# A change to a kernel

A Trainium2 kernel in raw Bass for eight cores. Each change is traced through the code before it is run; then its result is given, and at the end why.

## The inputs

From the reference program:

~~~python
kernel_name = 'mk_prb_d1_jaxref_1024_55f674'
~~~

The reference program's inputs, by name, type and shape, before any split over the cores:

~~~text
L0_attn_inputs: float32 [4, 8192, 1024]
L0_attn_W1: float32 [1024, 2048]
L0_attn_b1: float32 [2048]
L0_attn_W2: float32 [1024, 1024]
L0_attn_b2: float32 [1024]
L0_attn_conv_shared_weight: float32 [16, 15]
L0_ffn_w1: float32 [4096, 1024]
L0_ffn_conv_w: float32 [4096, 1, 3]
L0_ffn_conv_b: float32 [4096]
L0_ffn_w2: float32 [1024, 4096]
~~~

## The kernel

This version passes the check below.

~~~python
import numpy as np
import ml_dtypes
from contextlib import ExitStack
import concourse.bass as bass
import concourse.mybir as mybir
from concourse.bass_utils import run_bass_kernel_spmd
F32 = mybir.dt.float32
BF16 = mybir.dt.bfloat16
FP8 = mybir.dt.float8e4
I32 = mybir.dt.int32
Alu = mybir.AluOpType
Act = mybir.ActivationFunctionType
AX = mybir.AxisListType
D = 1024
E2 = 2048
HID = 4096
KC = 8
NH = 16
NK = 15
CORE_T = 4096
PADL = 128
HALO = 128
IN_T = PADL + CORE_T + HALO
NT = 33
NO = 32
NX = 4
TW = 142
MAGIC = 12582912.0
RSQ = 1597463007.0
WIN = 256
NW = 16
HC = 32
STEPS = NW * HC
FW = 8 + WIN + 8
LAG = 14
C_MX, C_S2 = 6, 8
RND0 = 12
NU = 64
SLOTS = 4
MU_STEP = 5
QU_STEP = 4
QU_FROM = 15
def bg_units(p):
    if 0 <= p and p * MU_STEP < NU:
        return [("mu", u) for u in range(p * MU_STEP, min(NU, (p + 1) * MU_STEP))]
    if p >= QU_FROM and (p - QU_FROM) * QU_STEP < NU:
        i = (p - QU_FROM) * QU_STEP
        return [("qu", u) for u in range(i, min(NU, i + QU_STEP))]
    return []
def build_nc():
    nc = bass.Bass("TRN2", target_bir_lowering=False)
    ap = lambda name, shape, dt, kind: nc.dram_tensor(name, shape, dt, kind=kind).ap()
    x_h = ap("xin", [IN_T, D], F32, "ExternalInput")
    W1_h = ap("W1", [D, E2], F32, "ExternalInput")
    b1_h = ap("b1r", [128, 512], F32, "ExternalInput")
    W2_h = ap("W2", [D, D], F32, "ExternalInput")
    b2b_h = ap("b2b", [128, D], F32, "ExternalInput")
    csw_h = ap("cswr", [128, NH * NK], F32, "ExternalInput")
    w1T_h = ap("fw1t", [D, HID], F32, "ExternalInput")
    cw_h = ap("fcw", [128, HC * 3], F32, "ExternalInput")
    cb_h = ap("fcb", [128, HC], F32, "ExternalInput")
    w2T_h = ap("fw2t", [HID, D], F32, "ExternalInput")
    idb_h = ap("identb", [128, 128], BF16, "ExternalInput")
    out_h = ap("out", [CORE_T, D], F32, "ExternalOutput")
    scr_n = ap("scr_n", [NT + 1, 128, D], BF16, "Internal")
    scr_r = ap("scr_r", [CORE_T, D], F32, "Internal")
    scr_T = ap("scr_T", [NH, 143 * 128], BF16, "Internal")
    ctx = ExitStack()
    ps = lambda name, shape, dt: ctx.enter_context(nc.psum_tensor(name, shape, dt))
    sem = lambda name: ctx.enter_context(nc.semaphore(name))
    sbk = lambda c, name, shape, dt=F32: c.enter_context(nc.sbuf_tensor(name, shape, dt))
    sb = lambda name, shape, dt=F32: sbk(ctx, name, shape, dt)
    q1 = sb("q1", [128, KC * HID], FP8)
    q2 = sb("q2", [128, HC * D], FP8)
    idb = sb("idb", [128, 128], BF16)
    idf = sb("idf", [128, 128])
    cwc = sb("cw_c", [128, HC * 3])
    cbc = sb("cb_c", [128, HC])
    qsum = sb("qsum", [128, 2 * 64])
    qsc = sb("qsc", [128, 8])
    rsp = sb("rsp", [128, 6], BF16)
    rspt = sb("rspt", [128, 4])
    onesb = sb("onesb", [128, 128], BF16)
    nTw = sb("nTw", [128, 2 * KC * FW], BF16)
    ca = ExitStack()
    sa = lambda name, shape, dt=F32: sbk(ca, name, shape, dt)
    W1s = sa("W1s", [128, KC * E2], BF16)
    xn = sa("xn", [128, D])
    xnT = sa("xnT", [128, 2 * D], BF16)
    xnb = sa("xnb", [128, D], BF16)
    nbf = sa("nbf", [128, D], BF16)
    nT = sa("nT", [128, 2 * D], BF16)
    sg = sa("sg", [128, 2 * 512])
    stg = sa("stg", [128, SLOTS * D])
    W2s = sa("W2s", [128, KC * D], BF16)
    convT = sa("convT", [128, KC * WIN], BF16)
    xglu = sa("xglu", [128, 5 * D], BF16)
    Tz = sa("Tz", [128, NH * TW], BF16)
    b2b = sa("b2b_c", [128, D])
    xr = sa("xr", [128, NX * D])
    rt = sa("rt", [128, 2 * D])
    brow = sa("brow", [128, 512], BF16)
    bsel = sa("bsel", [128, 4 * 128], BF16)
    lnc = sa("lnc", [128, 2 * 24])
    ca.close()
    cf = ExitStack()
    sf = lambda name, shape, dt=F32: sbk(cf, name, shape, dt)
    tapA = sf("tapA", [128, 3 * WIN])
    y4 = sf("y4", [128, 2 * 4 * WIN])
    ab4 = sf("ab4", [128, 2 * 4 * WIN])
    mx = sf("mx", [128, 4 * WIN])
    mf = sf("mf", [128, WIN])
    srow = sf("srow", [128, WIN])
    s2b = sf("s2b", [128, 2 * WIN])
    fcol = sf("fcol", [128, 16])
    h2a = sf("h2a", [128, HC * WIN])
    h2b = sf("h2b", [128, HC * WIN])
    n2T = sf("n2T", [128, 2 * HC * 128], BF16)
    qt = sf("qt", [128, 2 * D])
    ro = sf("ro", [128, 2 * D])
    cf.close()
    h2 = [h2a, h2b]
    bk = [ps(f"bk{i}", [128, 512], F32) for i in range(6)]
    bT = ps("bT", [128, 1024], BF16)
    bC = ps("bC", [128, 512], F32)
    bTf = bT[:].bitcast(F32)
    q1f = q1[:].bitcast(F32)
    q2f = q2[:].bitcast(F32)
    land = [q1f[:, i * D:(i + 1) * D] for i in range(8)] + [q2f[:, i * D:(i + 1) * D] for i in range(8)]
    fex = rt[:, 0:240]
    fmx = rt[:, 240:256]
    bcol = rt[:, 256:260]
    b1f = rt[:, D:D + 512]
    b1m = rt[:, D + 512:2 * D]
    zero = convT[:, 0:1144]
    f15 = convT[:, 1144:1144 + NH * NK]
    f1bank = [bk[0], bk[1], bk[2]]
    f2bank = [(bk[3], bk[4]), (bk[5], bTf)]
    d_c = sem("d_const")
    d_cw = sem("d_cw_consts")
    d_z = sem("d_zeros")
    d_t1 = sem("d_filter_stored")
    d_t2 = sem("d_toeplitz")
    d_w1 = [[sem(f"d_W1_{s}_{i}") for i in range(KC)] for s in range(2)]
    d_w2 = [sem(f"d_W2_{i}") for i in range(KC)]
    d_x = [sem(f"d_x{i}") for i in range(NX)]
    d_r = [sem("d_r0"), sem("d_r1")]
    d_n = [sem("d_n0"), sem("d_n1")]
    d_bg = [sem(f"d_stage{i}") for i in range(SLOTS)]
    d_nw = [sem("d_win0"), sem("d_win1")]
    d_rl = [sem("d_resid0"), sem("d_resid1")]
    d_xa = [sem("d_x_added0"), sem("d_x_added1")]
    d_o = [sem("d_out0"), sem("d_out1")]
    p_set = sem("p_memsets")
    p_rs = sem("p_rstd")
    p_ch = sem("p_chain")
    p_q = sem("p_h_scaled")
    a_exp = sem("a_exp")
    a_w1 = sem("a_W1_cast")
    a_w2 = sem("a_W2_cast")
    a_xb = sem("a_xn_bf16")
    a_xT = sem("a_xnT")
    a_sg = [sem("a_gate0"), sem("a_gate1")]
    a_cT = sem("a_convT")
    a_abs = sem("a_abs_sum")
    a_t = sem("a_w_scaled")
    a_q = sem("a_w_ternary")
    a_A = sem("a_tap_mid")
    a_h = sem("a_silu")
    a_ab = sem("a_abs_h")
    a_s2 = sem("a_s2b")
    v_ch = sem("v_chain")
    v_fs = sem("v_filter_shifted")
    v_f = sem("v_filter")
    v_br = sem("v_bias_rows")
    v_w1 = sem("v_W1_cast")
    v_bn = sem("v_stats")
    v_xn = sem("v_xn")
    v_n = sem("v_n_bf16")
    v_nT = sem("v_nT")
    v_gl = [sem("v_glu0"), sem("v_glu1")]
    v_r = sem("v_attn")
    v_cl = sem("v_w_clipped")
    v_sp = sem("v_scale_split")
    v_qs = sem("v_scales")
    v_B = sem("v_tap_left")
    v_Y = sem("v_taps")
    v_m = sem("v_running_max")
    v_fo = sem("v_max_folded")
    v_sr = sem("v_scale_rows")
    v_q = sem("v_h_rounded")
    v_o = sem("v_out")
    t_x = sem("t_xnT")
    t_n = sem("t_nT")
    t_w = [sem("t_W1_set0"), sem("t_W1_set1")]
    t_cv = sem("t_conv")
    t_o = sem("t_W2")
    t_sc = sem("t_scale_sum")
    t_f1 = sem("t_ffn1")
    t_mx = sem("t_maxT")
    t_s2 = sem("t_scaleT")
    t_f2 = sem("t_ffn2")
    xs = lambda p: xr[:, (p % NX) * D:(p % NX + 1) * D]
    xv = lambda t: t.rearrange("p (k c) -> p k c", k=KC)
    def conv_use(p, u):
        return 4 * ((p - 3) // 2) + u + 1
    def is_conv(p):
        return p % 2 == 1 and 3 <= p <= 33
    def is_w2(p):
        return p % 2 == 0 and 4 <= p <= 34
    def sp_n(e, p):
        e.wait_ge(v_nT, p + 1)
        e.dma_start(out=scr_n[p + 1], in_=nT[:, (p % 2) * D:(p % 2 + 1) * D]).then_inc(d_n[p % 2], 16)
    def sp_r(e, t):
        e.wait_ge(v_r, 2 * t + 2)
        e.dma_start(out=scr_r[t * 128:(t + 1) * 128, :], in_=rt[:, (t % 2) * D:(t % 2 + 1) * D]).then_inc(d_r[t % 2], 16)
    def sp_x(e, p):
        if p >= NX:
            e.wait_ge(v_xn, p - NX + 1)
        e.dma_start(out=xs(p), in_=x_h[PADL + 128 * p:PADL + 128 * (p + 1), :]).then_inc(d_x[p % NX], 16)
    def w1_load(e, s, kc):
        e.dma_start(out=land[s * KC + kc].rearrange("p (h c) -> p h c", h=2),
                    in_=W1_h[kc * 128:(kc + 1) * 128, :].rearrange("p (h c) -> p h c", h=2)[:, :, s * 512:(s + 1) * 512]
                    ).then_inc(d_w1[s][kc], 16)
    def sp_win(e, w):
        if w >= 2:
            e.wait_ge(t_f1, HC * (w - 1))
        nw = nTw[:, (w % 2) * KC * FW:(w % 2 + 1) * KC * FW].rearrange("p (k c) -> p k c", k=KC)
        for i in range(2):
            e.dma_start(out=nw[:, :, 8 + 128 * i:136 + 128 * i], in_=xv(scr_n[2 * w + 1 + i])).then_inc(d_nw[w % 2], 16)
        e.dma_start(out=nw[:, :, 0:8], in_=xv(scr_n[2 * w])[:, :, 120:128]).then_inc(d_nw[w % 2], 16)
        e.dma_start(out=nw[:, :, 264:272], in_=xv(scr_n[2 * w + 3])[:, :, 0:8]).then_inc(d_nw[w % 2], 16)
    def sp_resid(e, t):
        if t >= 2:
            e.wait_ge(d_o[t % 2], 16 * (t // 2))
        o = (t % 2) * D
        e.dma_start(out=ro[:, o:o + D], in_=scr_r[t * 128:(t + 1) * 128, :]).then_inc(d_rl[t % 2], 16)
    def sp_out(e, t):
        e.wait_ge(v_o, 2 * t + 2)
        e.dma_start(out=out_h[t * 128:(t + 1) * 128, :], in_=ro[:, (t % 2) * D:(t % 2 + 1) * D]).then_inc(d_o[t % 2], 16)
    def sp(e):
        sp_x(e, 0)
        for kc in range(0, KC, 2):
            w1_load(e, 0, kc)
        sp_x(e, 1)
        for kc in range(0, KC, 2):
            w1_load(e, 1, kc)
        sp_x(e, 2)
        e.wait_ge(p_set, 2)
        flat = scr_T.rearrange("h c -> (h c)").rearrange("(p c) -> p c", p=128)
        e.dma_start(out=flat[:, 0:1144], in_=zero).then_inc(d_z, 16)
        e.dma_start(out=flat[:, 1144:2288], in_=zero).then_inc(d_z, 16)
        e.dma_start(out=scr_n[0], in_=zero[:, 0:D]).then_inc(d_z, 16)
        sp_x(e, 3)
        for kc in range(KC):
            if kc % 2 == 0:
                e.wait_ge(v_w1, kc // 2 + 1)
            else:
                e.wait_ge(a_w1, kc // 2 + 1)
            e.dma_start(out=land[kc], in_=W2_h[kc * 128:(kc + 1) * 128, :]).then_inc(d_w2[kc], 16)
        e.wait_ge(d_z, 48)
        e.wait_ge(v_f, 1)
        e.dma_start(out=scr_T.rearrange("h (t c) -> t h c", c=143)[:, :, 0:NK],
                    in_=f15.rearrange("p (h c) -> p h c", h=NH)).then_inc(d_t1, 16)
        sp_n(e, 0)
        for p in range(0, 33):
            if p == 1:
                e.wait_ge(d_t1, 16)
                e.dma_start(out=Tz[:].rearrange("p (h c) -> p h c", h=NH),
                            in_=scr_T[:, 0:TW * 128].rearrange("h (t c) -> t h c", c=TW)).then_inc(d_t2, 16)
            if is_w2(p - 1):
                sp_r(e, p - 4)
            if p + 4 < NT:
                sp_x(e, p + 4)
            if p + 1 < NT:
                sp_n(e, p + 1)
            if is_w2(p):
                sp_r(e, p - 4)
        e.wait_ge(d_n[0], 16 * 17)
        e.wait_ge(d_n[1], 16 * 16)
        sp_win(e, 0)
        sp_win(e, 1)
        sp_r(e, 29)
        sp_r(e, 30)
        sp_r(e, 31)
        e.wait_ge(d_r[0], 16 * 16)
        e.wait_ge(d_r[1], 16 * 16)
        sp_resid(e, 0)
        sp_resid(e, 1)
        for t in range(NO):
            if t % 2 == 0 and t // 2 + 2 < NW:
                sp_win(e, t // 2 + 2)
            sp_out(e, t)
            if t + 2 < NO:
                sp_resid(e, t + 2)
        e.wait_ge(d_o[0], 16 * 16)
        e.wait_ge(d_o[1], 16 * 16)
    def pool_rstd(e, p):
        c = (p % 2) * 24
        v, y, t = lnc[:, c + 14:c + 15], lnc[:, c + 15:c + 16], lnc[:, c + 16:c + 17]
        yi = y.bitcast(I32)
        e.wait_ge(v_bn, p + 1)
        base = 10 * p
        e.tensor_scalar(yi, v.bitcast(I32), -0.5, RSQ, Alu.mult, Alu.add).then_inc(p_ch, 1)
        for it in range(3):
            e.wait_ge(p_ch, base + 3 * it + 1)
            e.tensor_scalar(t, y, y, v, Alu.mult, Alu.mult).then_inc(p_ch, 1)
            e.wait_ge(p_ch, base + 3 * it + 2)
            e.tensor_scalar(t, t, -0.5, 1.5, Alu.mult, Alu.add).then_inc(p_ch, 1)
            e.wait_ge(p_ch, base + 3 * it + 3)
            e.tensor_tensor(y, y, t, Alu.mult).then_inc(p_ch, 1)
        e.wait_ge(p_ch, base + 10)
        e.nop().then_inc(p_rs, 1)
    def pool_xr(e, t):
        e.wait_ge(d_rl[t % 2], 16 * (t // 2 + 1))
        o = (t % 2) * D
        e.dma_start(out=ro[:, o:o + D], in_=x_h[PADL + t * 128:PADL + (t + 1) * 128, :],
                    accum_op=Alu.add).then_inc(d_xa[t % 2], 16)
    def pool(e):
        e.dma_start(out=fex, in_=csw_h[:]).then_inc(d_c, 16)
        e.dma_start(out=idb[:], in_=idb_h[:]).then_inc(d_c, 16)
        e.dma_start(out=b1f, in_=b1_h[:]).then_inc(d_c, 16)
        e.memset(onesb[:], 1.0).then_inc(p_set, 1)
        e.memset(zero, 0.0).then_inc(p_set, 1)
        pool_rstd(e, 0)
        pool_rstd(e, 1)
        e.dma_start(out=b2b[:], in_=b2b_h[:]).then_inc(d_cw, 16)
        e.dma_start(out=cwc[:], in_=cw_h[:]).then_inc(d_cw, 16)
        e.dma_start(out=cbc[:], in_=cb_h[:]).then_inc(d_cw, 16)
        for p in range(2, NT):
            pool_rstd(e, p)
        e.wait_ge(v_r, 64)
        e.wait_ge(d_r[0], 16 * 16)
        e.wait_ge(d_r[1], 16 * 16)
        for w in range(NW):
            e.wait_ge(a_s2, w + 1)
            for c in range(8):
                ch8 = 8 * w + c
                t, hq = c // 4, c % 4
                if ch8 >= 2:
                    e.wait_ge(v_q, ch8 - 1)
                hin = h2[w % 2][:, hq * 8 * WIN:(hq + 1) * 8 * WIN].rearrange("p (h c) -> p h c", h=8)
                sv = s2b[:, (w % 2) * WIN + t * 128:(w % 2) * WIN + (t + 1) * 128]
                e.tensor_tensor(qt[:, (ch8 % 2) * D:(ch8 % 2 + 1) * D].rearrange("p (h c) -> p h c", h=8),
                                hin[:, :, t * 128:(t + 1) * 128], sv[:, None, :].to_broadcast([128, 8, 128]),
                                Alu.mult).then_inc(p_q, 1)
                if hq == 2:
                    pool_xr(e, 2 * w + t)
    def pe_tx(e, p):
        e.wait_ge(a_xb, p + 1)
        if p:
            e.wait_ge(v_nT, p)
        for kc in range(KC):
            i = e.transpose(bT[:, kc * 128:(kc + 1) * 128], xnb[:, kc * 128:(kc + 1) * 128], idb[:])
        i.then_inc(t_x, 1)
    def pe_tn(e, p):
        e.wait_ge(v_n, p + 1)
        e.wait_ge(a_xT, p + 1)
        for kc in range(KC):
            i = e.transpose(bT[:, kc * 128:(kc + 1) * 128], nbf[:, kc * 128:(kc + 1) * 128], idb[:])
        i.then_inc(t_n, 1)
    def w1_cast_wait(e, s, kc):
        if kc % 2 == 0:
            e.wait_ge(v_w1, 4 * s + kc // 2 + 1)
        else:
            e.wait_ge(a_w1, 4 * s + kc // 2 + 1)
    def pe_w1(e, p, s, ks):
        g, a = bk[2 * s], bk[2 * s + 1]
        xT = xnT[:, (p % 2) * D:(p % 2 + 1) * D]
        for kc in ks:
            if kc == 0:
                e.wait_ge(a_xT, p + 1)
                if p:
                    e.wait_ge(v_gl[s], p)
            if p == 0 and s == 0:
                w1_cast_wait(e, 0, kc)
            if p == 0 and s == 1:
                w1_cast_wait(e, 1, kc)
            lhs = xT[:, kc * 128:(kc + 1) * 128]
            w = W1s[:, kc * E2:(kc + 1) * E2]
            e.matmul(g[:, 0:512], lhs, w[:, D + 512 * s:D + 512 * s + 512], start=(kc == 0), stop=False)
            e.matmul(a[:, 0:512], lhs, w[:, 512 * s:512 * s + 512], start=(kc == 0), stop=False)
        if ks[-1] == KC - 1:
            if p == 0 and s == 0:
                e.wait_ge(v_br, 1)
            e.matmul(g[:, 0:512], bsel[:, (2 + s) * 128:(3 + s) * 128], brow[:], start=False, stop=True)
            e.matmul(a[:, 0:512], bsel[:, s * 128:(s + 1) * 128], brow[:], start=False, stop=True).then_inc(t_w[s], 1)
    def pe_conv(e, p, u):
        G = (p - 3) // 2
        n = conv_use(p, u)
        if n > 1:
            e.wait_ge(a_cT, n - 1)
        e.wait_ge(v_gl[u // 2], min(2 * G + 3, NT))
        if n == 1:
            e.wait_ge(d_t2, 16)
        for cc in range(2):
            for hp in range(2):
                h = 4 * u + 2 * cc + hp
                for j, (tau, lo, hi, o) in enumerate(((2 * G, 7, 142, 0), (2 * G + 1, 0, 135, 121),
                                                      (2 * G + 2, 0, 7, 249), (2 * G - 1, 135, 142, 0))):
                    if tau < 0:
                        continue
                    i = e.matmul(bC[hp * 64:(hp + 1) * 64, cc * 256 + o:cc * 256 + o + hi - lo],
                                 xglu[:, (tau % 5) * D + h * 64:(tau % 5) * D + (h + 1) * 64],
                                 Tz[:, h * TW + lo:h * TW + hi],
                                 start=(cc == 0 and j == 0), stop=True, skip_group_check=True)
        i.then_inc(t_cv, 1)
    def pe_w2(e, t):
        G = t // 2
        e.wait_ge(a_cT, 4 * G + 4)
        if t:
            e.wait_ge(v_r, 2 * t)
        for j in range(KC):
            if t == 0:
                e.wait_ge(a_w2, j + 1)
            lhs = convT[:, j * WIN + (t % 2) * 128:j * WIN + (t % 2 + 1) * 128]
            e.matmul(bk[4][:, 0:512], lhs, W2s[:, j * D:j * D + 512], start=(j == 0), stop=(j == KC - 1))
            i = e.matmul(bk[5][:, 0:512], lhs, W2s[:, j * D + 512:(j + 1) * D], start=(j == 0), stop=(j == KC - 1))
        i.then_inc(t_o, 1)
    def pe_f1(e, k):
        w, hc = k // HC, k % HC
        bank = f1bank[k % 3]
        if hc == 0:
            e.wait_ge(d_nw[w % 2], 64 * (w // 2 + 1))
        if k == 0:
            e.wait_ge(a_q, NU)
            e.wait_ge(v_gl[0], NT)
            e.wait_ge(a_sg[1], NT)
        if k >= 3:
            e.wait_ge(v_Y, k - 2)
        for kc in range(KC):
            o = ((w % 2) * KC + kc) * FW + 7
            i = e.matmul(bank[:, 0:258], q1[:, kc * HID + hc * 128:kc * HID + (hc + 1) * 128],
                         nTw[:, o:o + 258], start=(kc == 0), stop=(kc == KC - 1))
        i.then_inc(t_f1, 1)
    def pe_f2(e, v):
        t, u = v // 16, v % 16
        s = t % 2
        b0, b1 = f2bank[s]
        if u == 0 and t >= 2:
            e.wait_ge(v_o, 2 * (t - 1))
        if v == 0:
            e.wait_ge(v_gl[1], NT)
            e.wait_ge(v_r, 64)
        if u % 4 == 0:
            e.wait_ge(v_q, 4 * t + u // 4 + 1)
        for hc in (2 * u, 2 * u + 1):
            lhs = n2T[:, (s * HC + hc) * 128:(s * HC + hc + 1) * 128]
            e.matmul(b0[:, 0:512], lhs, q2[:, hc * D:hc * D + 512],
                     start=(hc == 0), stop=(hc == HC - 1))
            i = e.matmul(b1[:, 0:512], lhs, q2[:, hc * D + 512:(hc + 1) * D],
                         start=(hc == 0), stop=(hc == HC - 1))
        i.then_inc(t_f2, 1)
    def pe(e):
        e.wait_ge(d_c, 48)
        pe_tx(e, 0)
        pe_tn(e, 0)
        for p in range(0, NT):
            nx = p + 1 < NT
            if nx:
                pe_tx(e, p + 1)
            if is_conv(p):
                pe_conv(e, p, 0)
            if p == 14:
                e.wait_ge(v_sp, 1)
                e.wait_ge(a_cT, 24)
                for k3 in range(3):
                    i = e.matmul(bC[:, 0:2], onesb[:], rsp[:, 2 * k3:2 * k3 + 2], start=(k3 == 0), stop=(k3 == 2))
                i.then_inc(t_sc, 1)
            pe_w1(e, p, 0, range(0, KC))
            if nx:
                pe_tn(e, p + 1)
            if is_conv(p):
                pe_conv(e, p, 1)
            if is_w2(p):
                pe_w2(e, p - 4)
            pe_w1(e, p, 1, range(0, 4))
            if is_conv(p):
                pe_conv(e, p, 2)
            pe_w1(e, p, 1, range(4, KC))
            if is_conv(p):
                pe_conv(e, p, 3)
            if is_w2(p):
                pe_w2(e, p - 3)
        for u in range(4):
            pe_conv(e, 33, u)
            pe_f1(e, u)
        pe_w2(e, 30)
        pe_f1(e, 4)
        pe_f1(e, 5)
        pe_w2(e, 31)
        for k in range(STEPS + HC + LAG):
            w, j = k // HC - 1, k % HC
            if 0 <= w < NW and j == C_MX:
                e.wait_ge(v_fo, w + 1)
                if w:
                    e.wait_ge(a_s2, w)
                for t in range(2):
                    i = e.transpose(bC[:, t * 128:(t + 1) * 128], mf[:, t * 128:(t + 1) * 128], idf[:])
                i.then_inc(t_mx, 1)
            if 0 <= w < NW and j == C_S2:
                e.wait_ge(v_sr, w + 1)
                for t in range(2):
                    i = e.transpose(bC[:, 256 + t * 128:256 + (t + 1) * 128], srow[:, t * 128:(t + 1) * 128], idf[:])
                i.then_inc(t_s2, 1)
            if 6 <= k < STEPS:
                pe_f1(e, k)
            v = k - HC - LAG
            if v >= 0:
                pe_f2(e, v)
    def bg_load(e, n):
        u = n % NU
        dst = stg[:, (n % SLOTS) * D:(n % SLOTS + 1) * D]
        if u < 32:
            src = w1T_h[(u // 4) * 128:(u // 4 + 1) * 128, (u % 4) * D:(u % 4 + 1) * D]
        else:
            src = w2T_h[(u - 32) * 128:(u - 31) * 128, :]
        e.dma_start(out=dst, in_=src).then_inc(d_bg[n % SLOTS], 16)
    def act_bg(e, kind, u):
        n = u if kind == "mu" else NU + u
        buf = stg[:, (n % SLOTS) * D:(n % SLOTS + 1) * D]
        e.wait_ge(d_bg[n % SLOTS], 16 * (n // SLOTS + 1))
        if kind == "mu":
            e.activation(buf, buf, Act.Abs, accum_out=qsum[:, u:u + 1]).then_inc(a_abs, 1)
            if u >= 1 and n - 1 + SLOTS < 2 * NU:
                e.wait_ge(a_abs, u)
                bg_load(e, n - 1 + SLOTS)
        else:
            if u == 0:
                e.wait_ge(v_qs, 1)
                e.wait_ge(a_abs, NU)
                bg_load(e, n - 1 + SLOTS)
            e.activation(buf, buf, Act.Copy, bias=MAGIC, scale=qsc[:, 2 + u // 32:3 + u // 32]).then_inc(a_t, 1)
            if u:
                act_bg_fin(e, u - 1)
    def act_bg_fin(e, u):
        n = NU + u
        buf = stg[:, (n % SLOTS) * D:(n % SLOTS + 1) * D]
        e.wait_ge(v_cl, u + 1)
        if u < 32:
            dst = q1[:, (u // 4) * HID + (u % 4) * D:(u // 4) * HID + (u % 4 + 1) * D]
        else:
            dst = q2[:, (u - 32) * D:(u - 31) * D]
        e.activation(dst, buf, Act.Copy, bias=-MAGIC, saturate=False).then_inc(a_q, 1)
        if u >= 1 and n - 1 + SLOTS < 2 * NU:
            e.wait_ge(a_q, u)
            bg_load(e, n - 1 + SLOTS)
    def act_xb(e, p):
        e.wait_ge(v_xn, p + 1)
        if p:
            e.wait_ge(t_x, p)
        e.activation(xnb[:], xn[:], Act.Copy).then_inc(a_xb, 1)
    def act_xT(e, p):
        e.wait_ge(t_x, p + 1)
        if p >= 2:
            e.wait_ge(t_w[1], p - 1)
        e.activation(xnT[:, (p % 2) * D:(p % 2 + 1) * D], bT[:], Act.Copy).then_inc(a_xT, 1)
    def act_sig(e, p, s):
        e.wait_ge(t_w[s], p + 1)
        if p:
            e.wait_ge(v_gl[s], p)
        e.activation(sg[:, s * 512:(s + 1) * 512], bk[2 * s][:, 0:512], Act.Sigmoid).then_inc(a_sg[s], 1)
    def act_cv(e, p, u):
        n = conv_use(p, u)
        e.wait_ge(t_cv, n)
        if u == 0 and n > 1:
            e.wait_ge(t_o, 2 * ((p - 3) // 2))
        if n == 1:
            e.wait_ge(d_t1, 16)
        e.activation(convT[:, 2 * u * WIN:(2 * u + 2) * WIN], bC[:, 0:512], Act.Copy).then_inc(a_cT, 1)
    def act_A(e, k):
        hc = k % HC
        bank = f1bank[k % 3]
        e.wait_ge(t_f1, k + 1)
        if k >= 3:
            e.wait_ge(v_Y, k - 2)
        e.activation(tapA[:, (k % 3) * WIN:(k % 3 + 1) * WIN], bank[:, 1:1 + WIN], Act.Identity,
                     bias=cbc[:, hc:hc + 1], scale=cwc[:, hc * 3 + 1:hc * 3 + 2]).then_inc(a_A, 1)
    def act_silu(e, Q):
        w, q = Q // 8, Q % 8
        e.wait_ge(v_Y, 4 * Q + 4)
        if w >= 2 and q == 0:
            e.wait_ge(p_q, 8 * (w - 1))
        if Q == 8:
            e.wait_ge(d_r[0], 16 * 16)
            e.wait_ge(d_r[1], 16 * 16)
        e.activation(h2[w % 2][:, q * 1024:(q + 1) * 1024], y4[:, (Q % 2) * 1024:(Q % 2 + 1) * 1024],
                     Act.Silu).then_inc(a_h, 1)
    def act_abs(e, Q):
        w, q = Q // 8, Q % 8
        e.wait_ge(a_h, Q + 1)
        if Q >= 2:
            e.wait_ge(v_m, 7 * ((Q - 2) // 8) + max((Q - 2) % 8, 1))
        e.activation(ab4[:, (Q % 2) * 1024:(Q % 2 + 1) * 1024], h2[w % 2][:, q * 1024:(q + 1) * 1024],
                     Act.Abs).then_inc(a_ab, 1)
    def act_w1(e, s):
        for kc in range(1, KC, 2):
            e.wait_ge(d_w1[s][kc], 16)
            e.activation(W1s[:, kc * E2:(kc + 1) * E2].rearrange("p (h c) -> p h c", h=2)[:, :, s * 512:(s + 1) * 512],
                         land[s * KC + kc].rearrange("p (h c) -> p h c", h=2), Act.Copy).then_inc(a_w1, 1)
    def act(e):
        for s in range(2):
            for kc in range(1, KC, 2):
                w1_load(e, s, kc)
        e.wait_ge(v_fs, 1)
        e.activation(fex, fex, Act.Exp).then_inc(a_exp, 1)
        act_xb(e, 0)
        act_xT(e, 0)
        act_xb(e, 1)
        act_w1(e, 0)
        for n in range(SLOTS):
            bg_load(e, n)
        act_w1(e, 1)
        for p in range(0, 34):
            units = bg_units(p)
            if 1 <= p <= NT:
                act_sig(e, p - 1, 1)
            if is_conv(p - 1):
                act_cv(e, p - 1, 3)
            if p + 1 < NT:
                act_xT(e, p + 1)
            if is_conv(p) and p < NT:
                act_cv(e, p, 0)
            for kind, u in units[0:2]:
                act_bg(e, kind, u)
            if p + 2 < NT:
                act_xb(e, p + 2)
            if p < NT:
                act_sig(e, p, 0)
            if is_conv(p) and p < NT:
                act_cv(e, p, 1)
            for kind, u in units[2:]:
                act_bg(e, kind, u)
            if is_conv(p) and p < NT:
                act_cv(e, p, 2)
            if units and units[-1] == ("qu", NU - 1):
                act_bg_fin(e, NU - 1)
            if p == 1:
                for kc in range(KC):
                    e.wait_ge(d_w2[kc], 16)
                    e.activation(W2s[:, kc * D:(kc + 1) * D], land[kc], Act.Copy).then_inc(a_w2, 1)
        e.wait_ge(t_w[1], NT)
        e.wait_ge(v_gl[1], NT)
        e.wait_ge(d_n[0], 16 * 17)
        e.wait_ge(d_n[1], 16 * 16)
        for u in range(4):
            act_cv(e, 33, u)
            act_A(e, u)
        for k in range(STEPS + HC + LAG):
            w, j = k // HC - 1, k % HC
            if 4 <= k < STEPS:
                act_A(e, k)
            if k >= 4 and k % 4 == 0 and k // 4 - 1 < STEPS // 4:
                act_silu(e, k // 4 - 1)
            if k >= 4 and k % 4 == 1 and k // 4 - 1 < STEPS // 4:
                act_abs(e, k // 4 - 1)
            if 0 <= w < NW and j == C_S2:
                e.wait_ge(t_s2, w + 1)
                if w >= 2:
                    e.wait_ge(p_q, 8 * (w - 1))
                e.activation(s2b[:, (w % 2) * WIN:(w % 2 + 1) * WIN], bC[:, 256:512], Act.Copy).then_inc(a_s2, 1)
    chain = [0]
    def ch(i):
        chain[0] += 1
        i.then_inc(v_ch, 1)
    def cw(e):
        e.wait_ge(v_ch, chain[0])
    def dve_filter_shift(e):
        f3 = fex.rearrange("p (a b) -> p a b", b=NK)
        m3 = fmx.rearrange("p (a b) -> p a b", b=1)
        e.wait_ge(d_c, 48)
        ch(e.reduce_max(m3, f3, AX.X))
        cw(e)
        e.tensor_sub(f3, f3, m3.to_broadcast([128, NH, NK])).then_inc(v_fs, 1)
    def dve_filter(e):
        f3 = fex.rearrange("p (a b) -> p a b", b=NK)
        m3 = fmx.rearrange("p (a b) -> p a b", b=1)
        e.wait_ge(a_exp, 1)
        ch(e.reduce_sum(m3, f3, AX.X))
        cw(e)
        ch(e.reciprocal(fmx, fmx))
        cw(e)
        e.tensor_mul(f15.rearrange("p (a b) -> p a b", b=NK), f3, m3.to_broadcast([128, NH, NK])).then_inc(v_f, 1)
    def dve_bias_rows(e):
        ch(e.memset(brow[:], 0.0))
        cw(e)
        ch(e.tensor_copy(brow[0:32, :], b1f[0:32, :]))
        hib = xnT[:, D:D + 512]
        ch(e.tensor_copy(hib, b1f))
        cw(e)
        ch(e.tensor_copy(b1m, hib))
        cw(e)
        ch(e.tensor_sub(b1f, b1f, b1m))
        cw(e)
        ch(e.tensor_copy(brow[32:64, :], b1f[32:64, :]))
        ch(e.tensor_copy(hib, b1f))
        cw(e)
        ch(e.tensor_copy(b1m, hib))
        cw(e)
        ch(e.tensor_sub(b1f, b1f, b1m))
        cw(e)
        ch(e.tensor_copy(brow[64:96, :], b1f[64:96, :]))
        ch(e.tensor_copy(idf[:], idb[:]))
        cw(e)
        e.wait_ge(p_set, 1)
        ch(e.tensor_add(bcol, idf[:, 0:4], idf[:, 32:36]))
        cw(e)
        ch(e.tensor_add(bcol, bcol, idf[:, 64:68]))
        cw(e)
        for q in range(4):
            i = e.tensor_scalar_mul(bsel[:, q * 128:(q + 1) * 128], onesb[:], bcol[:, q:q + 1])
            if q < 3:
                ch(i)
        cw(e)
        i.then_inc(v_br, 1)
    def dve_w1(e, s):
        for kc in range(0, KC, 2):
            e.wait_ge(d_w1[s][kc], 16)
            e.tensor_copy(W1s[:, kc * E2:(kc + 1) * E2].rearrange("p (h c) -> p h c", h=2)[:, :, s * 512:(s + 1) * 512],
                          land[s * KC + kc].rearrange("p (h c) -> p h c", h=2)).then_inc(v_w1, 1)
    def ln_a(e, p):
        c = (p % 2) * 24
        e.wait_ge(d_x[p % NX], 16 * (p // NX + 1))
        ch(e.bn_stats(lnc[:, c:c + 6], xs(p)[:, 0:512]))
        ch(e.bn_stats(lnc[:, c + 6:c + 12], xs(p)[:, 512:1024]))
        cw(e)
        ch(e.bn_aggr(lnc[:, c + 12:c + 14], lnc[:, c:c + 12]))
        cw(e)
        e.tensor_scalar_add(lnc[:, c + 14:c + 15], lnc[:, c + 13:c + 14], 1e-5).then_inc(v_bn, 1)
    def ln_b(e, p):
        c = (p % 2) * 24
        e.wait_ge(p_rs, p + 1)
        if p:
            e.wait_ge(v_n, p)
        e.tensor_scalar(xn[:], xs(p), lnc[:, c + 12:c + 13], lnc[:, c + 15:c + 16],
                        Alu.subtract, Alu.mult).then_inc(v_xn, 1)
        e.wait_ge(v_xn, p + 1)
        ch(e.reduce_max(lnc[:, c + 17:c + 18], xn[:], AX.X, apply_absolute_value=True))
        cw(e)
        ch(e.tensor_scalar(lnc[:, c + 18:c + 19], lnc[:, c + 17:c + 18], 1e-5, 1.0 / 127.0, Alu.max, Alu.mult))
        cw(e)
        ch(e.reciprocal(lnc[:, c + 19:c + 20], lnc[:, c + 18:c + 19]))
        cw(e)
    def ln_c(e, p):
        c = (p % 2) * 24
        e.wait_ge(a_xb, p + 1)
        ch(e.tensor_scalar(xn[:], xn[:], lnc[:, c + 19:c + 20], MAGIC, Alu.mult, Alu.add))
        cw(e)
        if p:
            e.wait_ge(t_n, p)
        e.tensor_scalar(nbf[:], xn[:], MAGIC, lnc[:, c + 18:c + 19], Alu.subtract, Alu.mult).then_inc(v_n, 1)
    def dve_nT(e, p):
        e.wait_ge(t_n, p + 1)
        if p >= 2:
            e.wait_ge(d_n[p % 2], 16 * (p // 2))
        e.tensor_copy(nT[:, (p % 2) * D:(p % 2 + 1) * D], bT[:]).then_inc(v_nT, 1)
    def dve_glu(e, p, s):
        e.wait_ge(a_sg[s], p + 1)
        n = p - 5
        if n >= 0:
            G = (n - 1) // 2 + 1 if n % 2 else n // 2
            e.wait_ge(t_cv, min(4 * G + 2 * s + 2, 64))
        e.tensor_tensor(xglu[:, (p % 5) * D + 512 * s:(p % 5) * D + 512 * s + 512],
                        bk[2 * s + 1][:, 0:512], sg[:, s * 512:(s + 1) * 512], Alu.mult).then_inc(v_gl[s], 1)
    def dve_r(e, t):
        e.wait_ge(t_o, t + 1)
        if t == 0:
            e.wait_ge(d_cw, 48)
            e.wait_ge(v_br, 1)
            e.wait_ge(v_f, 1)
        if t >= 2:
            e.wait_ge(d_r[t % 2], 16 * (t // 2))
        r = rt[:, (t % 2) * D:(t % 2 + 1) * D]
        e.tensor_add(r[:, 0:512], bk[4][:, 0:512], b2b[:, 0:512]).then_inc(v_r, 1)
        e.tensor_add(r[:, 512:1024], bk[5][:, 0:512], b2b[:, 512:1024]).then_inc(v_r, 1)
    def dve_clip(e, kind, u):
        if kind == "mu":
            return
        n = NU + u
        buf = stg[:, (n % SLOTS) * D:(n % SLOTS + 1) * D]
        e.wait_ge(a_t, u + 1)
        e.tensor_scalar(buf, buf, MAGIC + 1.0, MAGIC - 1.0, Alu.min, Alu.max).then_inc(v_cl, 1)
    def dve_scales_split(e):
        e.wait_ge(a_abs, NU)
        S = qsc[:, 0:2]
        ch(e.reduce_sum(S.rearrange("p (a b) -> p a b", b=1),
                        qsum[:, 0:64].rearrange("p (a b) -> p a b", b=32), AX.X))
        cw(e)
        ch(e.tensor_copy(rsp[:, 0:2], S))
        cw(e)
        ch(e.tensor_copy(rspt[:, 0:2], rsp[:, 0:2]))
        cw(e)
        ch(e.tensor_sub(rspt[:, 2:4], S, rspt[:, 0:2]))
        cw(e)
        ch(e.tensor_copy(rsp[:, 2:4], rspt[:, 2:4]))
        cw(e)
        ch(e.tensor_copy(rspt[:, 0:2], rsp[:, 2:4]))
        cw(e)
        ch(e.tensor_sub(rspt[:, 2:4], rspt[:, 2:4], rspt[:, 0:2]))
        cw(e)
        e.tensor_copy(rsp[:, 4:6], rspt[:, 2:4]).then_inc(v_sp, 1)
    def dve_scales(e):
        e.wait_ge(t_sc, 1)
        ch(e.tensor_scalar(qsc[:, 0:2], bC[:, 0:2], 1.0 / (HID * D), 1e-5, Alu.mult, Alu.max))
        cw(e)
        ch(e.reciprocal(qsc[:, 2:4], qsc[:, 0:2]))
        e.wait_ge(d_cw, 48)
        ch(e.tensor_scalar_mul(cwc[:], cwc[:], qsc[:, 0:1]))
        cw(e)
        e.nop().then_inc(v_qs, 1)
    def dve_taps(e, k):
        hc = k % HC
        bank = f1bank[k % 3]
        A = tapA[:, (k % 3) * WIN:(k % 3 + 1) * WIN]
        Y = y4[:, (k % 8) * WIN:(k % 8 + 1) * WIN]
        e.wait_ge(a_A, k + 1)
        e.scalar_tensor_tensor(A, bank[:, 0:WIN], cwc[:, hc * 3:hc * 3 + 1], A, Alu.mult, Alu.add).then_inc(v_B, 1)
        e.wait_ge(v_B, k + 1)
        if k >= 8 and k % 4 == 0:
            e.wait_ge(a_h, k // 4 - 1)
        e.scalar_tensor_tensor(Y, bank[:, 2:2 + WIN], cwc[:, hc * 3 + 2:hc * 3 + 3], A,
                               Alu.mult, Alu.add).then_inc(v_Y, 1)
    def dve_max(e, Q):
        w, q = Q // 8, Q % 8
        if q == 0:
            return
        e.wait_ge(a_ab, Q + 1)
        b0, b1 = ab4[:, 0:1024], ab4[:, 1024:2048]
        if q == 1:
            if w:
                e.wait_ge(v_fo, w)
            e.tensor_max(mx[:], b0, b1).then_inc(v_m, 1)
        else:
            e.wait_ge(v_m, 7 * w + q - 1)
            e.tensor_max(mx[:], mx[:], b1 if q % 2 else b0).then_inc(v_m, 1)
        if q == 7:
            e.wait_ge(v_m, 7 * w + 7)
            ch(e.tensor_max(mx[:, 0:512], mx[:, 0:512], mx[:, 512:1024]))
            cw(e)
            if w:
                e.wait_ge(t_mx, w)
            e.tensor_max(mf[:], mx[:, 0:256], mx[:, 256:512]).then_inc(v_fo, 1)
    def dve_s2(e, w):
        e.wait_ge(t_mx, w + 1)
        o = (w % 2) * 8
        am, c2, s2, ec = (fcol[:, o + 2 * i:o + 2 * i + 2] for i in range(4))
        ch(e.reduce_max(am.rearrange("p (a b) -> p a b", b=1),
                        bC[:, 0:256].rearrange("p (a b) -> p a b", b=128), AX.X))
        cw(e)
        ch(e.tensor_scalar(c2, am, 1e-5, 1.0 / 127.0, Alu.max, Alu.mult))
        cw(e)
        ch(e.reciprocal(s2, c2))
        cw(e)
        if w:
            e.wait_ge(t_s2, w)
        e.tensor_copy(srow[:].rearrange("p (a b) -> p a b", b=128),
                      s2.rearrange("p (a b) -> p a b", b=1).to_broadcast([128, 2, 128])).then_inc(v_sr, 1)
        if w >= 2:
            e.wait_ge(v_o, 4 * (w - 1))
        ch(e.tensor_scalar_mul(ec, c2, qsc[:, 1:2]))
    def dve_round(e, c8):
        t, hq = c8 // 4, c8 % 4
        e.wait_ge(p_q, c8 + 1)
        if t >= 2:
            e.wait_ge(t_f2, 16 * (t - 2) + 4 * (hq + 1))
        o = ((t % 2) * HC + 8 * hq) * 128
        e.tensor_scalar(n2T[:, o:o + 1024], qt[:, (c8 % 2) * D:(c8 % 2 + 1) * D], MAGIC, MAGIC,
                        Alu.add, Alu.subtract).then_inc(v_q, 1)
    def dve_out(e, t):
        w = t // 2
        e.wait_ge(t_f2, 16 * (t + 1))
        e.wait_ge(d_xa[t % 2], 16 * (t // 2 + 1))
        if t % 2 == 0:
            cw(e)
        ec = fcol[:, (w % 2) * 8 + 6 + t % 2:(w % 2) * 8 + 7 + t % 2]
        r = ro[:, (t % 2) * D:(t % 2 + 1) * D]
        b = f2bank[t % 2]
        for i in range(2):
            rr = r[:, i * 512:(i + 1) * 512]
            e.scalar_tensor_tensor(rr, b[i][:, 0:512], ec, rr, Alu.mult, Alu.add).then_inc(v_o, 1)
    def dve(e):
        ln_a(e, 0)
        dve_filter_shift(e)
        ln_b(e, 0)
        ln_c(e, 0)
        dve_bias_rows(e)
        ln_a(e, 1)
        dve_nT(e, 0)
        dve_w1(e, 0)
        ln_b(e, 1)
        ln_c(e, 1)
        dve_w1(e, 1)
        dve_filter(e)
        ln_a(e, 2)
        for p in range(0, NT + 1):
            units = bg_units(p)
            if p >= 1:
                dve_glu(e, p - 1, 1)
            if p == 13:
                dve_scales_split(e)
            if p == 14:
                dve_scales(e)
            if is_w2(p - 1):
                dve_r(e, p - 4)
            for kind, u in units[0:1]:
                dve_clip(e, kind, u)
            if p + 2 < NT:
                ln_b(e, p + 2)
            for kind, u in units[1:2]:
                dve_clip(e, kind, u)
            if p < NT:
                dve_glu(e, p, 0)
            if p + 1 < NT:
                dve_nT(e, p + 1)
            for kind, u in units[2:3]:
                dve_clip(e, kind, u)
            if is_w2(p):
                dve_r(e, p - 4)
            if p + 2 < NT:
                ln_c(e, p + 2)
            for kind, u in units[3:]:
                dve_clip(e, kind, u)
            if p + 3 < NT:
                ln_a(e, p + 3)
        for k in range(STEPS + HC + LAG + 4):
            if k < STEPS:
                dve_taps(e, k)
            if k == 4:
                dve_r(e, 30)
            if k == 6:
                dve_r(e, 31)
            if k >= 6 and (k - 6) % 4 == 0 and (k - 6) // 4 < STEPS // 4:
                dve_max(e, (k - 6) // 4)
            w, j = k // HC - 1, k % HC
            if 0 <= w < NW and j == C_MX - 1:
                dve_s2(e, w)
            c8 = k - HC - RND0
            if c8 >= 0 and c8 % 4 == 0 and c8 // 4 < 8 * NW:
                dve_round(e, c8 // 4)
            t = k - HC - LAG - 17
            if t >= 0 and t % 16 == 0 and t // 16 < NO:
                dve_out(e, t // 16)
    with nc.Block() as block:
        @block.sync
        def _(e):
            sp(e)
        @block.vector
        def _(e):
            dve(e)
        @block.scalar
        def _(e):
            act(e)
        @block.gpsimd
        def _(e):
            pool(e)
        @block.tensor
        def _(e):
            pe(e)
    ctx.close()
    return nc
def prep_inputs(L0_attn_inputs, L0_attn_W1, L0_attn_b1, L0_attn_W2, L0_attn_b2,
                L0_attn_conv_shared_weight, L0_ffn_w1, L0_ffn_conv_w, L0_ffn_conv_b,
                L0_ffn_w2):
    x = np.asarray(L0_attn_inputs, dtype=np.float32)
    W1 = np.ascontiguousarray(np.asarray(L0_attn_W1, np.float32))
    b1 = np.asarray(L0_attn_b1, np.float32)
    W2 = np.ascontiguousarray(np.asarray(L0_attn_W2, np.float32))
    b2 = np.asarray(L0_attn_b2, np.float32)
    csw = np.asarray(L0_attn_conv_shared_weight, np.float32)
    fw1 = np.ascontiguousarray(np.asarray(L0_ffn_w1, np.float32))
    fcw = np.asarray(L0_ffn_conv_w, np.float32)
    fcb = np.asarray(L0_ffn_conv_b, np.float32)
    fw2 = np.ascontiguousarray(np.asarray(L0_ffn_w2, np.float32))
    b1r = np.zeros((128, 512), np.float32)
    for i in range(3):
        b1r[32 * i:32 * i + 4] = b1.reshape(4, 512)
    b2b = np.ascontiguousarray(np.broadcast_to(b2[None, :], (128, D)))
    ident = np.eye(128, dtype=np.float32).astype(ml_dtypes.bfloat16)
    def csw_rep(flip):
        c = csw if flip else csw[:, ::-1]
        return np.ascontiguousarray(np.broadcast_to(c.reshape(1, NH * NK), (128, NH * NK)))
    def cw_rep(flip):
        c = fcw[:, 0, ::-1] if flip else fcw[:, 0, :]
        return np.ascontiguousarray(c.reshape(HC, 128, 3).transpose(1, 0, 2).reshape(128, HC * 3))
    cb_rs = np.ascontiguousarray(fcb.reshape(HC, 128).T)
    fw1t = np.ascontiguousarray(fw1.T)
    fw2t = np.ascontiguousarray(fw2.T)
    in_maps = []
    for c in range(8):
        b, h = c // 2, c % 2
        xb = x[b]
        if h == 1:
            xb = xb[::-1]
        xpad = np.zeros((IN_T, D), np.float32)
        xpad[PADL:PADL + CORE_T] = xb[0:CORE_T]
        xpad[PADL + CORE_T:] = xb[CORE_T:CORE_T + HALO]
        in_maps.append({
            "xin": np.ascontiguousarray(xpad),
            "W1": W1, "b1r": b1r, "W2": W2, "b2b": b2b,
            "cswr": csw_rep(h == 1),
            "fw1t": fw1t, "fcw": cw_rep(h == 1), "fcb": cb_rs, "fw2t": fw2t,
            "identb": ident,
        })
    return in_maps
def kernel(L0_attn_inputs, L0_attn_W1, L0_attn_b1, L0_attn_W2, L0_attn_b2,
           L0_attn_conv_shared_weight, L0_ffn_w1, L0_ffn_conv_w, L0_ffn_conv_b,
           L0_ffn_w2):
    in_maps = prep_inputs(L0_attn_inputs, L0_attn_W1, L0_attn_b1, L0_attn_W2,
                          L0_attn_b2, L0_attn_conv_shared_weight, L0_ffn_w1,
                          L0_ffn_conv_w, L0_ffn_conv_b, L0_ffn_w2)
    nc = build_nc()
    res = run_bass_kernel_spmd(nc, in_maps, core_ids=list(range(8)))
    x = np.asarray(L0_attn_inputs)
    B, S, _ = x.shape
    out = np.empty((B, S, D), np.float32)
    for c in range(8):
        b, h = c // 2, c % 2
        oc = np.asarray(res.results[c]["out"])
        if h == 0:
            out[b, 0:CORE_T] = oc
        else:
            out[b, CORE_T:] = oc[::-1]
    return out
~~~

## The check

Each version is built for the chip and then run in the instruction-level simulator with its race detector on. The run must end, and the outputs must be finite and agree with the reference within bounds. A version can fail by a data race, a semaphore race, a deadlock, NaN or inf, wrong values, a read of memory that it has not written, or a refusal by the build. The simulator fills memory that was never written with NaN and refuses most reads of bytes that still belong to an earlier tile. The race detector takes semaphore waits and drains, with what follows from them, as order. Queue order serves between TensorE's matmuls and transposes, except in the row-tile case below; on another engine it does not order a compute instruction's write after an earlier compute instruction's read, whatever the distance. It also counts as data races, when nothing orders them, two engines on one PSUM bank and 32-partition quadrant, reads included; two matmuls from different row tiles of one tiling mode into one bank and quadrant; and two Pool instructions in which different Q7 cores both read or both write the same 16 partitions, the cores being counted from each operand's start partition. A wait on an engine's compute instruction covers its earlier compute instructions. Most reads of SBUF or PSUM bytes last written under another tensor's name are refused, padding included.

## Change 1, to the kernel above

~~~diff
--- before.py
+++ after.py
@@ -33,13 +33,17 @@
 STEPS = NW * HC
 FW = 8 + WIN + 8
 LAG = 14
-C_MX, C_S2 = 6, 8
-RND0 = 12
+C_MX, C_S2 = 5, 7
+RND0 = 11
 NU = 64
 SLOTS = 4
 MU_STEP = 5
 QU_STEP = 4
 QU_FROM = 15
+def on_pool(k):
+    return k % 2 == 1
+def n_pool(k):
+    return (k + 1) // 2
 def bg_units(p):
     if 0 <= p and p * MU_STEP < NU:
         return [("mu", u) for u in range(p * MU_STEP, min(NU, (p + 1) * MU_STEP))]
@@ -106,6 +110,8 @@
     cf = ExitStack()
     sf = lambda name, shape, dt=F32: sbk(cf, name, shape, dt)
     tapA = sf("tapA", [128, 3 * WIN])
+    tapB = sf("tapB", [128, 2 * WIN])
+    tapC = sf("tapC", [128, 2 * WIN])
     y4 = sf("y4", [128, 2 * 4 * WIN])
     ab4 = sf("ab4", [128, 2 * 4 * WIN])
     mx = sf("mx", [128, 4 * WIN])
@@ -155,6 +161,7 @@
     p_rs = sem("p_rstd")
     p_ch = sem("p_chain")
     p_q = sem("p_h_scaled")
+    p_Y = sem("p_taps_added")
     a_exp = sem("a_exp")
     a_w1 = sem("a_W1_cast")
     a_w2 = sem("a_W2_cast")
@@ -166,6 +173,7 @@
     a_t = sem("a_w_scaled")
     a_q = sem("a_w_ternary")
     a_A = sem("a_tap_mid")
+    a_C = sem("a_tap_right")
     a_h = sem("a_silu")
     a_ab = sem("a_abs_h")
     a_s2 = sem("a_s2b")
@@ -316,6 +324,29 @@
         o = (t % 2) * D
         e.dma_start(out=ro[:, o:o + D], in_=x_h[PADL + t * 128:PADL + (t + 1) * 128, :],
                     accum_op=Alu.add).then_inc(d_xa[t % 2], 16)
+    def pool_tap(e, k):
+        n = n_pool(k)
+        e.wait_ge(v_B, k + 1)
+        e.wait_ge(a_C, n + 1)
+        if k >= 8:
+            e.wait_ge(a_h, k // 4 - 1)
+        o = (n % 2) * WIN
+        e.tensor_tensor(y4[:, (k % 8) * WIN:(k % 8 + 1) * WIN], tapB[:, o:o + WIN], tapC[:, o:o + WIN],
+                        Alu.add).then_inc(p_Y, 1)
+    def pool_q(e, ch8):
+        w, c = ch8 // 8, ch8 % 8
+        t, hq = c // 4, c % 4
+        if c == 0:
+            e.wait_ge(a_s2, w + 1)
+        if ch8 >= 2:
+            e.wait_ge(v_q, ch8 - 1)
+        hin = h2[w % 2][:, hq * 8 * WIN:(hq + 1) * 8 * WIN].rearrange("p (h c) -> p h c", h=8)
+        sv = s2b[:, (w % 2) * WIN + t * 128:(w % 2) * WIN + (t + 1) * 128]
+        e.tensor_tensor(qt[:, (ch8 % 2) * D:(ch8 % 2 + 1) * D].rearrange("p (h c) -> p h c", h=8),
+                        hin[:, :, t * 128:(t + 1) * 128], sv[:, None, :].to_broadcast([128, 8, 128]),
+                        Alu.mult).then_inc(p_q, 1)
+        if hq == 2:
+            pool_xr(e, 2 * w + t)
     def pool(e):
         e.dma_start(out=fex, in_=csw_h[:]).then_inc(d_c, 16)
         e.dma_start(out=idb[:], in_=idb_h[:]).then_inc(d_c, 16)
@@ -332,20 +363,12 @@
         e.wait_ge(v_r, 64)
         e.wait_ge(d_r[0], 16 * 16)
         e.wait_ge(d_r[1], 16 * 16)
-        for w in range(NW):
-            e.wait_ge(a_s2, w + 1)
-            for c in range(8):
-                ch8 = 8 * w + c
-                t, hq = c // 4, c % 4
-                if ch8 >= 2:
-                    e.wait_ge(v_q, ch8 - 1)
-                hin = h2[w % 2][:, hq * 8 * WIN:(hq + 1) * 8 * WIN].rearrange("p (h c) -> p h c", h=8)
-                sv = s2b[:, (w % 2) * WIN + t * 128:(w % 2) * WIN + (t + 1) * 128]
-                e.tensor_tensor(qt[:, (ch8 % 2) * D:(ch8 % 2 + 1) * D].rearrange("p (h c) -> p h c", h=8),
-                                hin[:, :, t * 128:(t + 1) * 128], sv[:, None, :].to_broadcast([128, 8, 128]),
-                                Alu.mult).then_inc(p_q, 1)
-                if hq == 2:
-                    pool_xr(e, 2 * w + t)
+        for k in range(STEPS + HC + LAG):
+            if k < STEPS and on_pool(k):
+                pool_tap(e, k)
+            c8 = k - HC - C_S2
+            if c8 >= 0 and c8 % 4 == 0 and c8 // 4 < 8 * NW:
+                pool_q(e, c8 // 4)
     def pe_tx(e, p):
         e.wait_ge(a_xb, p + 1)
         if p:
@@ -417,6 +440,11 @@
             e.matmul(bk[4][:, 0:512], lhs, W2s[:, j * D:j * D + 512], start=(j == 0), stop=(j == KC - 1))
             i = e.matmul(bk[5][:, 0:512], lhs, W2s[:, j * D + 512:(j + 1) * D], start=(j == 0), stop=(j == KC - 1))
         i.then_inc(t_o, 1)
+    def bank_free(e, k):
+        if on_pool(k):
+            e.wait_ge(v_B, k + 1)
+        else:
+            e.wait_ge(v_Y, k + 1 - n_pool(k + 1))
     def pe_f1(e, k):
         w, hc = k // HC, k % HC
         bank = f1bank[k % 3]
@@ -427,7 +455,7 @@
             e.wait_ge(v_gl[0], NT)
             e.wait_ge(a_sg[1], NT)
         if k >= 3:
-            e.wait_ge(v_Y, k - 2)
+            bank_free(e, k - 3)
         for kc in range(KC):
             o = ((w % 2) * KC + kc) * FW + 7
             i = e.matmul(bank[:, 0:258], q1[:, kc * HID + hc * 128:kc * HID + (hc + 1) * 128],
@@ -573,12 +601,22 @@
         bank = f1bank[k % 3]
         e.wait_ge(t_f1, k + 1)
         if k >= 3:
-            e.wait_ge(v_Y, k - 2)
+            if on_pool(k - 3):
+                e.wait_ge(v_B, k - 2)
+            else:
+                e.wait_ge(v_Y, k - 2 - n_pool(k - 2))
         e.activation(tapA[:, (k % 3) * WIN:(k % 3 + 1) * WIN], bank[:, 1:1 + WIN], Act.Identity,
                      bias=cbc[:, hc:hc + 1], scale=cwc[:, hc * 3 + 1:hc * 3 + 2]).then_inc(a_A, 1)
+        if on_pool(k):
+            n = n_pool(k)
+            if n >= 2:
+                e.wait_ge(p_Y, n - 1)
+            e.activation(tapC[:, (n % 2) * WIN:(n % 2 + 1) * WIN], bank[:, 2:2 + WIN], Act.Copy,
+                         scale=cwc[:, hc * 3 + 2:hc * 3 + 3]).then_inc(a_C, 1)
     def act_silu(e, Q):
         w, q = Q // 8, Q % 8
-        e.wait_ge(v_Y, 4 * Q + 4)
+        e.wait_ge(v_Y, 2 * Q + 2)
+        e.wait_ge(p_Y, 2 * Q + 2)
         if w >= 2 and q == 0:
             e.wait_ge(p_q, 8 * (w - 1))
         if Q == 8:
@@ -813,13 +851,21 @@
         bank = f1bank[k % 3]
         A = tapA[:, (k % 3) * WIN:(k % 3 + 1) * WIN]
         Y = y4[:, (k % 8) * WIN:(k % 8 + 1) * WIN]
+        c0, c2 = cwc[:, hc * 3:hc * 3 + 1], cwc[:, hc * 3 + 2:hc * 3 + 3]
         e.wait_ge(a_A, k + 1)
-        e.scalar_tensor_tensor(A, bank[:, 0:WIN], cwc[:, hc * 3:hc * 3 + 1], A, Alu.mult, Alu.add).then_inc(v_B, 1)
+        if on_pool(k):
+            n = n_pool(k)
+            e.wait_ge(a_C, n + 1)
+            if n >= 2:
+                e.wait_ge(p_Y, n - 1)
+            e.scalar_tensor_tensor(tapB[:, (n % 2) * WIN:(n % 2 + 1) * WIN], bank[:, 0:WIN], c0, A,
+                                   Alu.mult, Alu.add).then_inc(v_B, 1)
+            return
+        e.scalar_tensor_tensor(A, bank[:, 0:WIN], c0, A, Alu.mult, Alu.add).then_inc(v_B, 1)
         e.wait_ge(v_B, k + 1)
         if k >= 8 and k % 4 == 0:
             e.wait_ge(a_h, k // 4 - 1)
-        e.scalar_tensor_tensor(Y, bank[:, 2:2 + WIN], cwc[:, hc * 3 + 2:hc * 3 + 3], A,
-                               Alu.mult, Alu.add).then_inc(v_Y, 1)
+        e.scalar_tensor_tensor(Y, bank[:, 2:2 + WIN], c2, A, Alu.mult, Alu.add).then_inc(v_Y, 1)
     def dve_max(e, Q):
         w, q = Q // 8, Q % 8
         if q == 0:
~~~

### Trace

1. Hunks in order.
- Constants: `C_MX, C_S2 = 5, 7`, `RND0 = 11`; new helpers `on_pool` (odd k) and `n_pool` (`(k + 1) // 2`).
- SBUF: `tapB` and `tapC`, [128, 512] F32 each, placed after `tapA` in the `cf` overlay; every later `cf` tensor moves up 4096 bytes.
- Semaphores: `p_Y`, `a_C`.
- Pool: `pool_tap` adds `tapB` and `tapC` into `y4`; `pool_q` is the old scaling body; the loop over w becomes a loop over k.
- PE: `bank_free` replaces `v_Y >= k - 2` in `pe_f1`.
- ACT: `act_A` has a new gate and, for odd k, a right-tap write into `tapC`; `act_silu` waits on `v_Y` and `p_Y`.
- DVE: `dve_taps` on odd k writes `tapB` and returns without `v_Y`.

2. Constants. In window w the last `dve_max` (q = 7) runs at k = 6 + 4(8w+7) = 32w + 34, so j = 2 of the next window. `dve_s2` is now at j = 4 and the PE transposes at j = 5 and 7. `v_fo` is incremented before `dve_s2` waits `t_mx`, so the shift alone closes no cycle. Closed.

3. Space and overlay. The `ca` tensors sum to 135808 bytes and remain the larger set; `cf` grows to 130112 bytes, so the peak does not grow. The small `cf` tensors now end at 31808, inside `W1s` (32768). `ro` is at 121920 to 130112, over the `xr` tail and over `rt` up to 130112, where before it reached only 126016. Is `rt` finished before `sp_resid(e, 1)` writes there? SP waits `d_r[0]` and `d_r[1]` at 256 first, and those stores follow all 64 `v_r`. Closed. `qt` at 113728 to 121920 lies only over `xr`, whose reads are DVE work ahead of `v_r` 64, which Pool waits for.

4. The helper. What does `n_pool(k)` count? Values for k = 0, 1, 2, 3, 4, 5 are 0, 1, 1, 2, 2, 3. That is the number of odd k' up to and including k. As an index of the odd step itself, k = 1 gives n = 1, k = 3 gives n = 2. The uses `a_C >= n + 1` treat n as a zero-based index, the number of Pool steps before k. For odd steps the zero-based number is k // 2, so n is one too large. Consequences need following at each use.

5. ACT at odd steps, by hand.
- k = 1: `n = 1`; `if n >= 2` is false; writes `tapC` half 1 and `a_C` becomes 1.
- k = 2: no Pool part.
- k = 3: waits `t_f1 >= 4`, then the gate for step 0, `v_Y >= 3 - 2 - n_pool(1)` = 0, then writes `tapA` slot 0. Next `n = 2`, so `e.wait_ge(p_Y, n - 1)` waits `p_Y >= 1`. Only afterwards would `a_C` become 2.

6. DVE at odd steps. k = 0 is the unchanged two-instruction path: `v_B` = 1, `v_Y` = 1. At k = 1 it waits `a_A >= 2` (met) and `e.wait_ge(a_C, n + 1)` with n = 1, so `a_C >= 2`. By step 5 that increment belongs to `act_A(3)`. The left tap of k = 1, and with it `v_B` = 2, sits behind this wait.

7. Pool at k = 1. `pool_tap` waits `v_B >= 2` and `a_C >= 2`, then increments `p_Y` to 1. No other line increments `p_Y`. The chain is: ACT k = 3 needs `p_Y >= 1` from Pool k = 1; Pool k = 1 needs `a_C >= 2` from ACT k = 3. That is a closed cycle with no dependence on timing. DVE k = 1 is stuck on the same count.

8. Is there a second cycle through the Pool prefix? Before its new loop Pool still executes `e.wait_ge(v_r, 64)` and the two `d_r` waits. The last `v_r` increments come from `dve_r(e, 31)` at DVE k = 6, after `dve_taps` for k = 0 to 6. At k = 3 DVE needs `p_Y >= n - 1` = 1, and Pool cannot reach any tap until `v_r` is 64. So DVE waits for Pool and Pool waits for DVE, independently of the off-by-one at `a_C`. The old code had no such loop because Pool took no part in the taps. This confirms the hang by another route.

9. `bank_free`. For an even step, `v_Y >= k + 1 - n_pool(k + 1)`: with k = 0 this is 1 - 1 = 0, with k = 2 it is 3 - 2 = 1, yet the increments needed are 1 and 2. So `pe_f1(3)` may write bank 0 with no wait on DVE's reads of bank 0 at step 0. Does another wait cover it? `pe_conv(e, 33, 3)` just before waits `a_cT` from `act_cv(33, 2)`, which ACT issues after `act_A(1)`, and `v_gl[1]` 33, both free of `dve_taps(0)`. The pair is unordered, and likewise `act_A(3)` writing `tapA` slot 0 against DVE's use of it. The Trainium skill on PSUM says engines must be kept apart by bank and quadrant. This is a real data-race fault. In likely timing, `pe_f1(3)` comes after three more convolution units and two more ACT copies, so the DVE reads probably precede it, but no semaphore says so.

10. Remaining places. `act_silu` waits `v_Y >= 2Q + 2` and `p_Y >= 2Q + 2`: four steps give two of each, correct. `y4` reuse in `pool_tap` at k >= 8 waits `a_h >= k // 4 - 1`; for k = 9 that is 1, the SiLU of quad 0, correct. `tensor_tensor` on Pool has SBUF operands only, which suits the engine's lack of PSUM access. The ACT Copy with a [128, 1] scale and a PSUM input is legal by the skill's ScalarE description.

11. Weighing. Two independent cycles stop Pool, ACT and DVE at tap steps 1 to 3, on every schedule, so no output is written. The unordered reuse of bank 0 and `tapA` slot 0 also lies before the stall and is the main rival, if the detector reports as accesses happen. The certain stop ranks first: the forecast is a deadlock, with a data race as the alternative.

Verdict before the run: it deadlocks (chance of passing: 1 in 100).

### Result

The version failed with a data race.

~~~text
PsumBankConflict: PSUM bank conflict (core 0): PE WRITE(bk0) and the earlier DVE READ(bk0) both use PSUM bank 0, partitions 0-31, and nothing orders them: the earlier instruction is DVE instruction #596 and engine PE is only synchronized with DVE instructions through #592.
Prior Instruction I-1823 : DVE TensorScalarPtr out=[dt.float32@y4_set:[[2048, 128], [1, 256]]] in=[dt.float32@bk0_set+2:[[512, 128], [1, 256]], dt.float32@cw_c_set+2:[[96, 128], [1, 1]], dt.float32@tapA_set:[[768, 128], [1, 256]]] op0=AluOpType.mult reverse0=False op1=AluOpType.add reverse1=False apply_transpose=False is_tensor_scalar_addr=False is_scalar_tensor_tensor=True is_tensor_tensor_scan=False negate_second_output=False  update:S[v_taps]++1
Current Instruction I-15007 :  PE Matmult out=[dt.float32@bk0_set:[[512, 128], [1, 258]]] in=[dt.bfloat16@nTw_set+7:[[4352, 128], [1, 258]], dt.float8e4@q1_set+384:[[32768, 128], [1, 128]]] start_tensor_calc=True stop_tensor_calc=False tile_size=(128, 128) tile_position=(0, 0) 
~~~

## Trying a fix

Steps 4 and 9: DVE #596 is step 0's `v_taps` read of `bk0`; PE `pe_f1(3)` (`q1_set+384`) knows DVE only through #592. `n_pool` must return `k // 2`, correcting every user. Step 8's cycle remains, so Pool's prefix waits belong at the first `pool_q`.

~~~diff
--- before.py
+++ after.py
@@ -44,5 +44,5 @@
     return k % 2 == 1
 def n_pool(k):
-    return (k + 1) // 2
+    return k // 2
 def bg_units(p):
     if 0 <= p and p * MU_STEP < NU:
@@ -337,4 +337,8 @@
         w, c = ch8 // 8, ch8 % 8
         t, hq = c // 4, c % 4
+        if ch8 == 0:
+            e.wait_ge(v_r, 64)
+            e.wait_ge(d_r[0], 16 * 16)
+            e.wait_ge(d_r[1], 16 * 16)
         if c == 0:
             e.wait_ge(a_s2, w + 1)
@@ -361,7 +365,4 @@
         for p in range(2, NT):
             pool_rstd(e, p)
-        e.wait_ge(v_r, 64)
-        e.wait_ge(d_r[0], 16 * 16)
-        e.wait_ge(d_r[1], 16 * 16)
         for k in range(STEPS + HC + LAG):
             if k < STEPS and on_pool(k):
~~~

`pe_f1(3)` and `act_A(3)` now wait `v_Y >= 1`, and Pool at k = 1 needs only `a_C >= 1`. Pool can tap before DVE reaches k = 6, so `v_r` still gets to 64. The risk is the overlay: early Pool writes touch only `y4`, over `W1s`, whose reads `v_B` and `a_C` cover; `qt` and, through `p_q`, `n2T` stay behind the moved waits. A pass is likely. Chance of passing: 90 in 100.

The patched version passed the check.

The pass confirms the two repairs together: the corrected index cures the race by restoring the `v_Y` thresholds that `bank_free` and `act_A` need, and the patch keeps the Pool taps and the earlier constants (not run on a chip). No run showed the wait cycles or tested either part alone, so the move of the Pool waits rests on the code. It drops no order that the taps need: `v_B` and `a_C` cover `y4`, and the moved waits still precede the first `qt` write.

## Why change 1 failed

The deciding rule is in the check: two engines on one PSUM bank and 32-partition quadrant need an order between them, reads included. Before the change `e.wait_ge(v_Y, k - 2)` in `pe_f1` gave it, asking for 1 at k = 3. After the change `bank_free(e, 0)` asks for `0 + 1 - n_pool(1)`, which is 0 with the index one too large.

The second fault, which no run reached, is a plain deadlock rule: a wait may not stand ahead of work that its own count depends on.

A chip would be harmed (not run): the Trainium skill's PSUM page says that a TensorE write and a VectorE read that overlap on one bank and quadrant raise an error, and that the reader mostly gets wrong data. Whether these two overlap depends on timing; the wait cycles described in the trace would hang any schedule that reached them.

The trace in hindsight. Step 11 went wrong: "The certain stop ranks first". Step 9 had already computed the zero threshold and found the exact pair. Step 11 assumed without checking that a certain deadlock outranks an unordered access. PE is not in the cycle of step 7: with a zero gate it issues `pe_f1(3)`, and stops only at `pe_f1(4)`, where `bank_free(e, 1)` asks `v_B >= 2`. The conflict is flagged when the access is made; a deadlock shows only once nothing can move.

Step 8 has two limits: its wait falls at k = 3 only because the index is one too large, and in the failing version DVE is already held at k = 1 by `a_C >= 2`. With `k // 2` alone a cycle through the Pool prefix would still close. ACT would stop in `act_silu(e, 0)` at `p_Y >= 2`, before `act_A(5)`; DVE would then stop at k = 5 on `a_A >= 6`, short of `dve_r(e, 31)` at k = 6, on which Pool's `v_r` 64 rests. The patched version has neither cycle: the new index removes the `a_C` one, and moving the `v_r` and `d_r` waits to the first `pool_q` removes the other. The index also restores the `tapA` slot 0 gate that step 9 faulted.

To carry over. When a change splits one completion counter by step parity, evaluate each new wait at the first reuse; a threshold of 0 is a missing wait. Before ranking a deadlock above a race, check whether the racing engine can still issue its access before it stalls.
